# A change to a kernel

A Trainium2 kernel in Tile for eight cores. Each change is traced through the code before it is run; then its result is given, and at the end why.

## The inputs

From the reference program:

~~~python
kernel_name = 'mk_seq_preln_d1_jaxref_r8_a8c573'
_drawn_inputs = setup_float32
def setup_float32(seed: int=0):
    np.random.seed(seed)
    _w = jnp.asarray
    def _L0_attn_setup():
        import jax, jax.numpy as jnp
        import numpy as np
        B, T, E, H = (2, 256, 128, 16)
        D = E // H
        key = jax.random.key(0)
        k = jax.random.split(key, 6)
        return {'x': jax.random.normal(k[0], (B, T, E), dtype=jnp.float32), 'w_att_val': jax.random.normal(k[1], (H, D, D), dtype=jnp.float32) * (6.0 / D) ** 0.5, 'wv_w': jax.random.normal(k[2], (E, E), dtype=jnp.float32) * E ** (-0.5), 'wv_b': jnp.zeros((E,), dtype=jnp.float32), 'out_w': jax.random.normal(k[3], (E, E), dtype=jnp.float32) * E ** (-0.5), 'out_b': jnp.zeros((E,), dtype=jnp.float32)}
    _L0_attn_in = _L0_attn_setup()
    def _L0_ffn_setup():
        import jax, jax.numpy as jnp
        import numpy as np
        B, T, C, E, K, CAP, H = (8, 256, 128, 8, 2, 512, 512)
        key = jax.random.key(0)
        ks = jax.random.split(key, 6)
        s = 0.02
        return {'x': jax.random.normal(ks[0], (B, T, C), jnp.float32), 'rw1': s * jax.random.normal(ks[1], (C, H), jnp.float32), 'rb1': jnp.zeros((H,), jnp.float32), 'rw2': s * jax.random.normal(ks[2], (H, E), jnp.float32), 'rb2': jnp.zeros((E,), jnp.float32), 'ew1': s * jax.random.normal(ks[3], (E, C, H), jnp.float32), 'eb1': jnp.zeros((E, H), jnp.float32), 'ew2': s * jax.random.normal(ks[4], (E, H, C), jnp.float32), 'eb2': jnp.zeros((E, C), jnp.float32)}
    _L0_ffn_in = _L0_ffn_setup()
    _d = {'L0_attn_x': _L0_attn_in['x'], 'L0_attn_w_att_val': _L0_attn_in['w_att_val'], 'L0_attn_wv_w': _L0_attn_in['wv_w'], 'L0_attn_wv_b': _L0_attn_in['wv_b'], 'L0_attn_out_w': _L0_attn_in['out_w'], 'L0_attn_out_b': _L0_attn_in['out_b'], 'L0_ffn_rw1': _L0_ffn_in['rw1'], 'L0_ffn_rb1': _L0_ffn_in['rb1'], 'L0_ffn_rw2': _L0_ffn_in['rw2'], 'L0_ffn_rb2': _L0_ffn_in['rb2'], 'L0_ffn_ew1': _L0_ffn_in['ew1'], 'L0_ffn_eb1': _L0_ffn_in['eb1'], 'L0_ffn_ew2': _L0_ffn_in['ew2'], 'L0_ffn_eb2': _L0_ffn_in['eb2']}
    _x0 = _d['L0_attn_x']
    _d['L0_attn_x'] = jax.random.normal(jax.random.fold_in(jax.random.key(0), 1), (8, 512, 128), dtype=_x0.dtype)
    del _x0
    return _d
def setup_float32(seed=0):
    import zlib
    import numpy as np
    out = dict(_drawn_inputs(seed))
    spreads = {'L0_attn_wv_b': (0.0, 0.1),
     'L0_attn_out_b': (0.0, 0.1),
     'L0_ffn_rb1': (0.0, 0.1),
     'L0_ffn_rb2': (0.0, 0.1),
     'L0_ffn_eb1': (0.0, 0.757),
     'L0_ffn_eb2': (0.0, 0.1)}
    factors = {'L0_ffn_ew1': 2.693}
    for name, (base, spread) in spreads.items():
        noise = np.random.default_rng([zlib.crc32(name.encode()), seed]).standard_normal(out[name].shape)
        drawn = base * np.exp(spread * noise) if base else spread * noise
        out[name] = jnp.asarray(drawn.astype(out[name].dtype))
    for name, factor in factors.items():
        out[name] = (out[name] * factor).astype(out[name].dtype)
    return out
def setup_inputs():
    return {k: jnp.asarray(v).astype(jnp.bfloat16) for k, v in setup_float32(0).items()}
~~~

## The kernel

This version passes the check below.

~~~python
import numpy as np
import ml_dtypes
import concourse.bass as bass
import concourse.tile as tile
from concourse import mybir
from concourse.replica_groups import get_dma_mask_from_physical
from concourse.libnrt import CoreAddress, logical_to_physical_core_id
BF = mybir.dt.bfloat16
F32 = mybir.dt.float32
AF = mybir.ActivationFunctionType
OP = mybir.AluOpType
PSUM = bass.MemoryType.PSUM
def input_shard_spec():
    return {"L0_attn_x": (("core_a", "core_b", "hbm"), None, None)}
def kernel(tc, ins, outs):
    nc = tc.nc
    out = outs[0]
    x_d = ins["L0_attn_x"]
    NCH, NH, D, E, NE, HID = 4, 16, 8, 128, 8, 512
    cmat = np.zeros((128, 272), np.float32)
    cmat[:, 0:128] = np.eye(128)
    cmat[:, 128:256] = np.triu(np.ones((128, 128)), 1)
    cmat[:, 256:272] = np.kron(np.eye(16), np.ones((8, 1)))
    cmat_d = nc.inline_tensor(cmat.astype(ml_dtypes.bfloat16), name="cmat")
    rk = np.zeros((8, 8, 128), np.float32)
    for p in range(8):
        rk[p, :p, :] = 1.0
    rk_d = nc.inline_tensor(rk, name="rankmask")
    LIMIT = 75.0
    SCALE = 1.0 / float(np.sqrt(8.0))
    groups = [list(range(8))]
    with (
        tc.tile_pool(name="const", bufs=1) as cp,
        tc.tile_pool(name="pp", bufs=20) as pp,
        tc.tile_pool(name="hp", bufs=4) as hp,
        tc.tile_pool(name="wk", bufs=2) as wk,
        tc.tile_pool(name="sc", bufs=5, space=PSUM) as scp,
        tc.tile_pool(name="zp", bufs=1, space=PSUM) as zp,
        tc.tile_pool(name="mp", bufs=1, space=PSUM) as mp,
        tc.tile_pool(name="op", bufs=1, space=PSUM) as op_,
    ):
        xt = cp.tile([128, NCH, E], BF, name="xt")
        cm = cp.tile([128, 272], BF, name="cm")
        wbd = cp.tile([128, 4, 128], BF, name="wbd")
        wat = cp.tile([128, 8], BF, name="wat")
        wvn = cp.tile([128, 128], BF, name="wvn")
        won = cp.tile([128, 128], BF, name="won")
        wvb = cp.tile([128, 1], BF, name="wvb")
        outb = cp.tile([1, 128], BF, name="outb")
        rb2b = cp.tile([128, NE], BF, name="rb2b")
        wraw = cp.tile([128, 9, HID], BF, name="wraw")
        wlast = cp.tile([128, 9, HID], BF, name="wlast")
        w1 = cp.tile([128, 9, HID], BF, name="w1")
        w2 = cp.tile([128, NE, 4, E], BF, name="w2")
        rw2 = cp.tile([128, 4, NE], BF, name="rw2")
        b2b = cp.tile([128, NE, E], BF, name="b2b")
        rmask = cp.tile([8, 128], F32, name="rmask")
        ident, tri, blk = cm[:, 0:128], cm[:, 128:256], cm[:, 256:272]
        rw1_d, ew1_d = ins["L0_ffn_rw1"], ins["L0_ffn_ew1"]
        xpad = cp.tile([128, NCH, NH, 32], BF, name="xpad")
        nc.gpsimd.memset(wbd[:].bitcast(mybir.dt.uint32), 0)
        nc.gpsimd.memset(xpad[:].bitcast(mybir.dt.uint32), 0)
        nc.gpsimd.memset(xpad[:, :, :, 8:9], 1.0)
        nc.sync.dma_start(out=xt[:], in_=x_d.rearrange("b (p c) e -> p (b c) e", c=NCH))
        nc.scalar.dma_start(out=cm[:], in_=cmat_d[:])
        nc.scalar.dma_start(out=wvn[:], in_=ins["L0_attn_wv_w"][:, :])
        watt = ins["L0_attn_w_att_val"].rearrange("(g j) d e -> j d g e", j=4)
        for j in range(4):
            nc.sync.dma_start(out=wbd[32 * j:32 * j + 8, :, 32 * j:32 * j + 8], in_=watt[j])
        nc.sync.dma_start(out=wat[:], in_=ins["L0_attn_w_att_val"].rearrange("h d e -> (h d) e"))
        nc.sync.dma_start(out=won[:], in_=ins["L0_attn_out_w"][:, :])
        nc.sync.dma_start(out=wvb[:], in_=ins["L0_attn_wv_b"].rearrange("(p o) -> p o", o=1))
        nc.sync.dma_start(out=outb[:], in_=ins["L0_attn_out_b"].rearrange("(o e) -> o e", o=1))
        nc.sync.dma_start(out=wraw[:, 0, :], in_=rw1_d[:, :])
        nc.sync.dma_start(out=wlast[:, 0, :], in_=rw1_d[127:128, :].broadcast_to([128, HID]))
        nc.sync.dma_start(out=wraw[:, 1:9, :], in_=ew1_d.rearrange("e c h -> c e h"))
        nc.sync.dma_start(
            out=wlast[:, 1:9, :],
            in_=ew1_d[:, 127:128, :].rearrange("e c h -> c e h").broadcast_to([128, NE, HID]),
        )
        nc.sync.dma_start(out=rw2[:], in_=ins["L0_ffn_rw2"].rearrange("(j p) e -> p j e", p=128))
        nc.sync.dma_start(
            out=rb2b[:], in_=ins["L0_ffn_rb2"].rearrange("(o e) -> o e", o=1).broadcast_to([128, NE]))
        nc.sync.dma_start(out=w2[:], in_=ins["L0_ffn_ew2"].rearrange("e (j p) c -> p e j c", p=128))
        nc.sync.dma_start(
            out=b2b[:],
            in_=ins["L0_ffn_eb2"].rearrange("(o e) c -> o e c", o=1).broadcast_to([128, NE, E]),
        )
        nc.sync.dma_start(out=w1[127:128, 0, :], in_=ins["L0_ffn_rb1"].rearrange("(o h) -> o h", o=1))
        nc.sync.dma_start(out=w1[127:128, 1:9, :], in_=ins["L0_ffn_eb1"].rearrange("(o e) h -> o e h", o=1))
        pid = nc.sync.partition_id()
        nc.sync.dma_start(out=rmask[:], in_=rk_d[bass.ds(pid, 1)].rearrange("o r m -> (o r) m"))
        cnt_sb = cp.tile([1, 8], F32, name="cnt_sb")
        cnt_all = cp.tile([8, 8], F32, name="cnt_all")
        mine = [cp.tile([128, E], BF, name=f"mine{c}") for c in range(NCH)]
        fin = [cp.tile([128, 8, E], BF, name=f"fin{c}") for c in range(NCH)]
        dgs = [cp.tile([128, NE, 128], BF, name=f"dg{c}") for c in range(NCH)]
        ones_row = cp.tile([1, 128], BF, name="ones_row")
        ones_col = cp.tile([128, 1], BF, name="ones_col")
        eps = cp.tile([128, 1], F32, name="eps")
        vaug = cp.tile([128, NCH, NH, 9], BF, name="vaug")
        x2 = [cp.tile([128, 128], BF, name=f"x2_{i}") for i in range(2)]
        wz = cp.tile([128, 512], BF, name="wz")
        nc.vector.memset(wz[:], 0.0)
        nc.vector.memset(eps[:], 1e-5)
        mhalf = cp.tile([128, 1], F32, name="mhalf")
        nc.vector.memset(mhalf[:], -0.5)
        nc.vector.memset(ones_row[:], 1.0)
        nc.vector.memset(ones_col[:], 1.0)
        nc.gpsimd.memset(vaug[:, :, :, 8:9], 1.0)
        for i in range(2):
            nc.gpsimd.memset(x2[i][:, 127:128], 1.0)
        nc.scalar.preload_act_table_set("natural_log_exp_and_others")
        with tc.collective(replica_groups=groups, sems=5, shared_outs=[cnt_all[:]] + [f[:] for f in fin]) as cc, tc.manual_schedule():
            s_cnt, *s_fin = cc.sems
            st = wk.tile([128, NCH, 6], F32, name="st")
            mv = wk.tile([128, NCH, 2], F32, name="mv")
            for c in range(NCH):
                nc.vector.bn_stats(out=st[:, c, :], in_=xt[:, c, :])
            for c in range(NCH):
                nc.vector.bn_aggr(out=mv[:, c, :], in_=st[:, c, :])
            lnv = wk.tile([128, NCH], F32, name="lnv")
            rstd = wk.tile([128, NCH], F32, name="rstd")
            nc.scalar.activation(lnv[:], mv[:, :, 1], AF.Ln, bias=eps[:])
            nc.scalar.activation(rstd[:], lnv[:], AF.Exp, scale=-0.5)
            xn = cp.tile([128, NCH, E], BF, name="xn")
            for c in range(NCH):
                nc.vector.tensor_scalar(
                    out=xpad[:, c, :, 0:8], in0=xt[:, c, :].rearrange("p (h d) -> p h d", d=8),
                    scalar1=mv[:, c, 0:1], scalar2=rstd[:, c:c + 1], op0=OP.subtract, op1=OP.mult,
                )
            def norm_x(c):
                nc.vector.tensor_scalar(
                    out=xn[:, c, :], in0=xt[:, c, :], scalar1=mv[:, c, 0:1], scalar2=rstd[:, c:c + 1],
                    op0=OP.subtract, op1=OP.mult,
                )
            xg = cp.tile([128, 4, 512], BF, name="xg")
            xw = cp.tile([128, 4, 512], BF, name="xw")
            wvT = cp.tile([128, 128], BF, name="wvT")
            woT = cp.tile([128, 128], BF, name="woT")
            xT = cp.tile([128, 512], BF, name="xT")
            xres = cp.tile([128, NCH, E], F32, name="xres")
            cb = cp.tile([128, 128], F32, name="cb")
            x1 = cp.tile([128, NCH, E], F32, name="x1")
            x2T = cp.tile([128, NCH, 128], BF, name="x2T")
            yall = cp.tile([128, NCH, NE, E], BF, name="yall")
            mask = cp.tile([128, NCH, NE], BF, name="mask")
            gate = cp.tile([128, NCH, NE], F32, name="gate")
            lsa = cp.tile([128, NCH, NE], F32, name="lsa")
            mxa = cp.tile([128, NCH, NE], F32, name="mxa")
            ob = op_.tile([128, 512], F32, name="o")
            o_r = ob[:, 0:144].rearrange("p (h d) -> p h d", d=9)
            hop_a = ob[:, 144:208].bitcast(BF)
            hop_b = ob[:, 256:384]
            hop_c = ob[:, 384:392]
            def warm(n):
                t = mp.tile([128, 512], F32, name="m")
                for _ in range(n):
                    nc.tensor.matmul(t[:], lhsT=wz[:, 0:128], rhs=wz[:], start=True, stop=True)
            def group_t(g, t):
                for c in range(NCH):
                    nc.tensor.transpose(t[:, 128 * c:128 * c + 128], xpad[:, c, 4 * g:4 * g + 4, :], ident)
                nc.vector.tensor_copy(out=xg[:, g, :], in_=t)
            def xw_chunk(c, g0, g1, pool, name, act):
                t = pool.tile([128, 4, 128], F32, name=name)
                for g in range(g0, g1):
                    nc.tensor.matmul(
                        t[:, g, :], lhsT=wbd[:, g, :], rhs=xg[:, g, 128 * c:128 * c + 128], start=True, stop=True)
                gs, cs = slice(g0, g1), slice(128 * c, 128 * c + 128)
                if act:
                    nc.scalar.activation(xw[:, gs, cs], t[:, gs, :], AF.Copy)
                else:
                    nc.vector.tensor_copy(out=xw[:, gs, cs], in_=t[:, gs, :])
            pss, pts = {}, {}
            def burst(p, mid=None):
                c, g = divmod(p, 4)
                for j in range(4):
                    pss[4 * p + j] = scp.tile([128, 4, 128], F32, name="s")
                for js in ((0, 0), (1, 0), (2, 0), (0, 1), (1, 1), (2, 1), (0, 2), (1, 2), (2, 2), (3, 0),
                           (0, 3), (1, 3), (2, 3), (3, 1), (3, 2), (3, 3)):
                    j, s = js
                    if js == (3, 0) and mid:
                        mid()
                    nc.tensor.matmul(
                        pss[4 * p + j][:, s, :],
                        lhsT=xg[32 * j:32 * j + 32, g, 128 * s:128 * s + 128],
                        rhs=xw[32 * j:32 * j + 32, g, 128 * c:128 * c + 128],
                        start=True, stop=True,
                    )
            def expo(m):
                pt = pts[m] = pp.tile([128, 4, 128], BF, name="p")
                nc.scalar.activation(pt[:], pss.pop(m)[:], AF.Exp, scale=SCALE)
            def pv(m):
                h = m % 16
                pt = pts.pop(m)
                for s in range(4):
                    nc.tensor.matmul(
                        o_r[:, h, :], lhsT=pt[:, s, :], rhs=vaug[:, s, h, :], start=(s == 0), stop=(s == 3))
            wd = cp.tile([128, NH, 8], BF, name="wd")
            sq = cp.tile([128, 2, 512], BF, name="sq")
            nmax = cp.tile([16, 2], F32, name="nmax")
            ones16 = cp.tile([16, 1], F32, name="ones16")
            base = cp.tile([128, 1], F32, name="base")
            nc.gpsimd.memset(ones16[:], 1.0)
            nc.gpsimd.memset(base[:], float(np.exp(SCALE)))
            nc.gpsimd.tensor_tensor(
                out=wd[:], in0=wat[:].unsqueeze(1).broadcast_to([128, NH, 8]),
                in1=blk.unsqueeze(2).broadcast_to([128, NH, 8]), op=OP.mult)
            flag = cp.tile([1, 1], mybir.dt.int32, name="flag")
            flag_rv = []
            def check():
                nc.vector.tensor_tensor(out=sq[:, 0, :], in0=xT[:], in1=xT[:], op=OP.mult)
                t = zp.tile([128, 512], F32, name="z")
                nc.tensor.matmul(t[:], lhsT=wd[:].rearrange("p h d -> p (h d)"), rhs=xT[:], start=True, stop=True)
                nc.vector.tensor_copy(out=sq[:, 1, :], in_=t[:])
                nc.vector.tensor_tensor(out=sq[:, 1, :], in0=sq[:, 1, :], in1=sq[:, 1, :], op=OP.mult)
                yield
                for k in range(2):
                    t = (mp, zp)[k].tile([16, 512], F32, name="mz"[k])
                    nc.tensor.matmul(t[:], lhsT=blk, rhs=sq[:, k, :], start=True, stop=True)
                    nc.vector.reduce_max(out=nmax[:, k:k + 1], in_=t[:], axis=mybir.AxisListType.X)
                    yield
                over = wk.tile([16, 1], F32, name="over")
                nc.vector.tensor_scalar(
                    out=over[:], in0=nmax[:, 0:1], scalar1=nmax[:, 1:2], scalar2=(LIMIT / SCALE) ** 2,
                    op0=OP.mult, op1=OP.is_gt)
                t = mp.tile([1, 1], F32, name="m")
                nc.tensor.matmul(t[:], lhsT=over[:], rhs=ones16[:], start=True, stop=True)
                nc.vector.tensor_copy(out=flag[:], in_=t[:])
            def guard(chunks, redo, ring):
                if not flag_rv:
                    flag_rv.append(nc.values_load(flag[0:1, 0:1], engines=[
                        mybir.EngineType.PE, mybir.EngineType.DVE, mybir.EngineType.Pool]))
                with tc.If(flag_rv[0] != 0, preferred_fallthrough_block=True):
                    mxp = cp.tile([128, 4, 128], BF, name=f"mxp{chunks[0]}")
                    nc.vector.memset(mxp[:].bitcast(mybir.dt.uint32), 0)
                    n = 0
                    for c in chunks:
                        for g in range(4):
                            for j in range(4):
                                t = (mp, zp)[n % 2].tile([128, 512], F32, name="mz"[n % 2])
                                n += 1
                                nc.tensor.matmul(
                                    t[:], lhsT=xw[32 * j:32 * j + 32, g, 128 * c:128 * c + 128],
                                    rhs=xg[32 * j:32 * j + 32, g, :], start=True, stop=True)
                                nc.vector.reduce_max(
                                    out=mxp[:, g, 32 * j + 8:32 * j + 9], in_=t[:], axis=mybir.AxisListType.X)
                        t = mp.tile([128, 4, 128], BF, name="m")
                        for g in range(4):
                            nc.tensor.transpose(t[:, g, :], mxp[:, g, :], ident)
                        nc.vector.tensor_tensor(
                            out=xw[:, :, 128 * c:128 * c + 128], in0=xw[:, :, 128 * c:128 * c + 128], in1=t[:],
                            op=OP.subtract)
                    for m in ring + redo:
                        c, h = divmod(m, 16)
                        g, j = divmod(h, 4)
                        t = pss[m] if m in ring else (mp, zp)[m % 2].tile([128, 4, 128], F32, name="mz"[m % 2])
                        for s in range(4):
                            nc.tensor.matmul(
                                t[:, s, :], lhsT=xg[32 * j:32 * j + 32, g, 128 * s:128 * s + 128],
                                rhs=xw[32 * j:32 * j + 32, g, 128 * c:128 * c + 128], start=True, stop=True)
                        if m in redo:
                            sf = wk.tile([128, 512], F32, name="sf")
                            nc.vector.tensor_copy(out=sf[:], in_=t[:].rearrange("p s t -> p (s t)"))
                            nc.gpsimd.tensor_tensor(
                                out=pts[m][:].rearrange("p s t -> p (s t)"), in0=base[:].broadcast_to([128, 512]),
                                in1=sf[:], op=OP.pow)
            def post(c):
                rz = wk.tile([128, NH, 1], F32, name="rz")
                nc.vector.reciprocal(out=rz[:], in_=o_r[:, :, 8:9])
                on = wk.tile([128, NH, 8], BF, name="on")
                nc.vector.tensor_tensor(out=on[:], in0=o_r[:, :, 0:8], in1=rz[:].broadcast_to([128, NH, 8]), op=OP.mult)
                yield
                nc.tensor.transpose(hop_a, on[:].rearrange("p h d -> p (h d)"), ident)
                oT = wk.tile([128, 128], BF, name="oT")
                nc.vector.tensor_copy(out=oT[:], in_=hop_a)
                yield
                nc.tensor.matmul(hop_b, lhsT=oT[:], rhs=woT[:], start=True, stop=True)
                nc.vector.tensor_tensor(out=x1[:, c, :], in0=hop_b, in1=xres[:, c, :], op=OP.add)
                st2 = wk.tile([128, 6], F32, name="st2")
                mv2 = wk.tile([128, 2], F32, name="mv2")
                nc.vector.bn_stats(out=st2[:], in_=x1[:, c, :])
                nc.vector.bn_aggr(out=mv2[:], in_=st2[:])
                nc.vector.tensor_scalar(out=mv2[:, 1:2], in0=mv2[:, 1:2], scalar1=1e-5, scalar2=None, op0=OP.add)
                yield
                r2 = wk.tile([128, 1], F32, name="r2")
                nc.gpsimd.tensor_tensor(out=r2[:], in0=mv2[:, 1:2], in1=mhalf[:], op=OP.pow)
                xx = x2[c % 2]
                nc.vector.tensor_scalar(
                    out=xx[:, 0:127], in0=x1[:, c, 0:127], scalar1=mv2[:, 0:1], scalar2=r2[:],
                    op0=OP.subtract, op1=OP.mult,
                )
                yield
                nc.tensor.transpose(hop_a, xx[:], ident)
                nc.vector.tensor_copy(out=x2T[:, c, :], in_=hop_a)
                yield
                hr = wk.tile([128, 4, 128], BF, name="hr")
                if c < 3:
                    z = zp.tile([128, 4, 128], F32, name="z")
                    for j in range(4):
                        nc.tensor.matmul(z[:, j, :], lhsT=w1[:, 0, 128 * j:128 * j + 128], rhs=x2T[:, c, :], start=True, stop=True)
                    nc.vector.tensor_scalar(out=hr[:], in0=z[:], scalar1=0.0, scalar2=None, op0=OP.max)
                else:
                    for q in range(2):
                        z = scp.tile([128, 2, 128], F32, name="s")
                        for j in range(2):
                            jj = 2 * q + j
                            nc.tensor.matmul(z[:, j, :], lhsT=w1[:, 0, 128 * jj:128 * jj + 128], rhs=x2T[:, c, :], start=True, stop=True)
                        if q == 0:
                            nc.vector.tensor_scalar(out=hr[:, 0:2, :], in0=z[:], scalar1=0.0, scalar2=None, op0=OP.max)
                        else:
                            nc.scalar.activation(hr[:, 2:4, :], z[:], AF.Relu)
                yield
                for j in range(4):
                    nc.tensor.matmul(hop_c, lhsT=hr[:, j, :], rhs=rw2[:, j, :], start=(j == 0), stop=(j == 3))
                ls = lsa[:, c, :]
                nc.vector.tensor_tensor(out=ls, in0=hop_c, in1=rb2b[:], op=OP.add)
                mx = mxa[:, c, :]
                nc.vector.max(out=mx, in_=ls)
                nc.vector.tensor_scalar(out=mask[:, c, :], in0=ls, scalar1=mx[:, 1:2], scalar2=None, op0=OP.is_ge)
            def gates():
                df = wk.tile([128, NCH, NE], F32, name="df")
                nc.gpsimd.tensor_tensor(
                    out=df[:], in0=lsa[:], in1=mxa[:, :, 0:1].broadcast_to([128, NCH, NE]), op=OP.subtract)
                ex = wk.tile([128, NCH, NE], F32, name="ex")
                nc.scalar.activation(ex[:], df[:], AF.Exp)
                eg = wk.tile([128, NCH, NE], F32, name="eg")
                nc.gpsimd.tensor_tensor(out=eg[:], in0=ex[:], in1=mask[:], op=OP.mult)
                sm = wk.tile([128, NCH, 1], F32, name="sm")
                nc.vector.reduce_sum(out=sm[:], in_=eg[:], axis=mybir.AxisListType.X)
                rs = wk.tile([128, NCH, 1], F32, name="rs")
                nc.vector.reciprocal(out=rs[:], in_=sm[:])
                nc.gpsimd.tensor_tensor(
                    out=gate[:], in0=eg[:], in1=rs[:].broadcast_to([128, NCH, NE]), op=OP.mult)
            hhs, ys = {}, {}
            zs = {}
            yq = []
            def l1(i, pool, name, nw=0):
                c, e = divmod(i, 8)
                z = zs[i] = pool.tile([128, 4, 128], F32, name=name)
                for _ in range(nw):
                    nc.tensor.matmul(z[:, 0:3, :], lhsT=wz[:, 0:128], rhs=wz[:, 0:384], start=True, stop=True)
                for j in range(4):
                    nc.tensor.matmul(z[:, j, :], lhsT=w1[:, 1 + e, 128 * j:128 * j + 128], rhs=x2T[:, c, :], start=True, stop=True)
            def relu(i, act):
                hh = hhs[i] = hp.tile([128, 4, 128], BF, name="h")
                if act:
                    nc.scalar.activation(hh[:], zs.pop(i)[:], AF.Relu)
                else:
                    nc.vector.tensor_scalar(out=hh[:], in0=zs.pop(i)[:], scalar1=0.0, scalar2=None, op0=OP.max)
            def l2(i, pool, name):
                c, e = divmod(i, 8)
                if e % 4 == 0:
                    ys[c] = pool.tile([128, 4, E], F32, name=name)
                hh = hhs.pop(i)
                for j in range(4):
                    nc.tensor.matmul(ys[c][:, e % 4, :], lhsT=hh[:, j, :], rhs=w2[:, e, j, :], start=(j == 0), stop=(j == 3))
                if e % 4 == 3:
                    yq.append((c, e, ys[c]))
            def yevac():
                while yq:
                    c, e, y = yq.pop(0)
                    nc.vector.tensor_tensor(out=yall[:, c, e - 3:e + 1, :], in0=y[:], in1=b2b[:, e - 3:e + 1, :], op=OP.add)
            warm(8)
            twv = ob[:, 0:128].bitcast(BF)
            nc.tensor.transpose(twv[:, 0:128], wvn[:], ident)
            nc.tensor.transpose(twv[:, 128:256], won[:], ident)
            nc.vector.tensor_copy(out=wvT[:], in_=twv[:, 0:128])
            nc.vector.tensor_copy(out=woT[:], in_=twv[:, 128:256])
            group_t(0, scp.tile([128, 512], BF, name="s")[:])
            norm_x(0)
            xw_chunk(0, 0, 1, scp, "s", True)
            group_t(1, mp.tile([128, 512], BF, name="m")[:])
            burst(0)
            expo(0)
            xw_chunk(0, 1, 2, mp, "m", False)
            expo(1)
            tw = zp.tile([128, 512], F32, name="z")
            def warm_z(n):
                for _ in range(n):
                    nc.tensor.matmul(tw[:], lhsT=wz[:, 0:128], rhs=wz[:], start=True, stop=True)
            warm_z(1)
            group_t(2, mp.tile([128, 512], BF, name="m")[:])
            group_t(3, ob[:, 128:384].bitcast(BF))
            warm_z(1)
            norm_x(1)
            norm_x(2)
            norm_x(3)
            burst(1)
            xw_chunk(0, 2, 4, mp, "m", False)
            t = zp.tile([128, 512], BF, name="z")
            for c in range(NCH):
                nc.tensor.transpose(t[:, 128 * c:128 * c + 128], xn[:, c, :], ident)
            nc.vector.tensor_copy(out=xT[:], in_=t[:])
            chk = check()
            expo(2)
            tw = zp.tile([128, 512], F32, name="z")
            expo(3)
            expo(4)
            expo(5)
            burst(2)
            next(chk)
            next(chk)
            t = mp.tile([128, NCH, NH, 8], F32, name="m")
            for c in range(NCH):
                nc.tensor.matmul(t[:, c, :, :], lhsT=xT[:, 128 * c:128 * c + 128], rhs=wvT[:], start=True, stop=True)
            nc.vector.tensor_copy(out=vaug[:, :, :, 0:8], in_=t[:])
            def fold(i, eng):
                eng.tensor_tensor(
                    out=w1[0:127, i, :], in0=wraw[0:127, i, :], in1=wlast[0:127, i, :], op=OP.subtract)
            def setup_res():
                t = mp.tile([128, 128], F32, name="m")
                nc.tensor.matmul(t[:], lhsT=wvb[:].broadcast_to([128, 128]), rhs=woT[:], start=True, stop=False)
                nc.tensor.matmul(t[:], lhsT=ones_row[:], rhs=outb[:], start=False, stop=True)
                nc.vector.tensor_copy(out=cb[:], in_=t[:])
                for c in range(NCH):
                    nc.gpsimd.tensor_tensor(out=xres[:, c, :], in0=xt[:, c, :], in1=cb[:], op=OP.add)
                for i in (0, 2, 4, 6):
                    fold(i, nc.gpsimd)
                for c in range(NCH):
                    nc.gpsimd.memset(fin[c][:].bitcast(mybir.dt.uint32), 0)
            HOPS = (2, 4, 5, 10, 11, 14)
            gens = {}
            n1 = n2 = 0
            due = {}
            def hops(m, only):
                for c in list(gens):
                    d = m - 16 * (c + 1)
                    if d in HOPS and not only:
                        next(gens[c], None)
            npv = 0
            PV = {15: 6, 16: 11, 17: 16}
            for m in range(5, 64):
                j, p = m % 4, m // 4
                hops(m, True)
                if m + 1 < 64 and m != 15:
                    expo(m + 1)
                if m == 14:
                    expo(16)
                if j == 1 and 2 < p + 1 < 16:
                    burst(p + 1, (lambda: next(chk, None)) if m == 13 else None)
                while npv < PV.get(m, m if m > 17 and j in (0, 2) else 0):
                    pv(npv)
                    npv += 1
                if m in (17, 32, 48):
                    gens[m // 16 - 1] = post(m // 16 - 1)
                    next(gens[m // 16 - 1])
                hops(m, False)
                for i in due.pop(m, ()):
                    relu(i, False)
                yevac()
                if m in (15, 19, 21, 23, 25):
                    fold({15: 1, 19: 3, 21: 5, 23: 7, 25: 8}[m], nc.vector)
                if m == 15:
                    setup_res()
                if m == 9:
                    next(chk)
                if m in (11, 18, 22):
                    xw_chunk({11: 1, 18: 2, 22: 3}[m], 0, 4, zp, "z", False)
                if m == 14:
                    guard((0, 1), list(range(npv, m + 3)), list(range(m + 3, 4 * (p + 2))))
                if m == 25:
                    guard((2, 3), [], [])
                if 8 < m < 31 and j != 1 and m not in (9, 10, 11, 12, 14, 15, 16, 18, 22, 25):
                    warm(1)
                if j == 2 and n2 < n1 - 1:
                    l2(n2, mp, "m")
                    n2 += 1
                if j == 3 and m % 16 != 11 and 16 * (n1 // 8 + 1) + 15 <= m:
                    l1(n1, zp, "z", 1)
                    due.setdefault(min(63, m + 1), []).append(n1)
                    n1 += 1
            for i in due.pop(63, ()):
                relu(i, False)
            gen = post(3)
            pv(62)
            pv(63)
            next(gen)
            ybank = 0
            def start_unit(act):
                nonlocal n1
                l1(n1, scp, "s")
                relu(n1, act)
                n1 += 1
            def end_unit():
                nonlocal n2, ybank
                if n2 % 4 == 0:
                    ybank ^= 1
                l2(n2, *((zp, "z") if ybank else (mp, "m")))
                n2 += 1
            start_unit(True)
            while n2 < n1 - 1:
                end_unit()
            for n, flush in ((1, False), (3, True), (1, False), (1, False), (1, True), (0, False)):
                next(gen, None)
                for i in range(n):
                    if n1 < 24:
                        start_unit(True)
                        if i == 0 and flush:
                            yevac()
                        end_unit()
            cps = ob[0:1, 400:408]
            for c in range(NCH):
                nc.tensor.matmul(cps, lhsT=ones_col[:], rhs=mask[:, c, :], start=(c == 0), stop=(c == 3))
            nc.vector.tensor_copy(out=cnt_sb[:], in_=cps)
            gates()
            inc = cc.remote_dma_broadcast_einops(cnt_all[:], cnt_sb[:], remote_sem=s_cnt, repeat="R p c -> S (R p) c")
            cc.wait_inc(s_cnt, inc, acquire=[cnt_all[:]])
            po = ob[:, 0:32].rearrange("p (c e) -> p c e", e=8)
            for cq in range(NCH):
                nc.tensor.matmul(
                    po, lhsT=tri, rhs=mask[:, cq:cq + 1, :].broadcast_to([128, NCH, NE]), start=(cq == 0), stop=False,
                )
            for cq in range(NCH):
                for c in range(cq + 1, NCH):
                    nc.tensor.matmul(po[:, c, :], lhsT=ident, rhs=mask[:, cq, :], start=False, stop=False)
            while n2 < 32:
                if n1 < 32:
                    start_unit(n1 % 2 == 0)
                if n1 - n2 > 2 or n1 == 32:
                    end_unit()
                    yevac()
            nc.tensor.matmul(
                po, lhsT=rmask[:], rhs=cnt_all[:].unsqueeze(1).broadcast_to([8, NCH, NE]), start=False, stop=True)
            gk = wk.tile([128, NCH, NE], F32, name="gk")
            nc.vector.scalar_tensor_tensor(out=gk[:], in0=po, scalar=512.0, in1=gate[:], op0=OP.is_lt, op1=OP.mult)
            pfs = {}
            for c in range(NCH + 1):
                if c < NCH:
                    dg = dgs[c]
                    for e in range(NE):
                        if e % 8 in (2, 5, 7):
                            nc.scalar.activation(dg[:, e, :], ident, AF.Copy, scale=gk[:, c, e:e + 1])
                        else:
                            nc.vector.tensor_scalar(out=dg[:, e, :], in0=ident, scalar1=gk[:, c, e:e + 1], scalar2=None, op0=OP.mult)
                    ps = pfs[c] = scp.tile([128, E], F32, name="s")
                    for e in range(NE):
                        nc.tensor.matmul(ps[:], lhsT=dg[:, e, :], rhs=yall[:, c, e, :], start=(e == 0), stop=(e == NE - 1))
                if c:
                    nc.vector.tensor_tensor(out=mine[c - 1][:], in0=pfs[c - 1][:], in1=x1[:, c - 1, :], op=OP.add)
            for arm in tc.SwitchCoreId([mybir.EngineType.Pool], n=128):
                r = arm.logical % 8
                if r == 0:
                    total = 0
                    for q in range(1, 8):
                        sender = logical_to_physical_core_id(arm.logical + q, 0)
                        total += bin(get_dma_mask_from_physical(sender, arm.pa.phys)).count("1")
                    for c in range(NCH):
                        cc.wait_inc(s_fin[c], total, acquire=[fin[c][:]])
                else:
                    tp = logical_to_physical_core_id(arm.logical - r, 0)
                    tgt = CoreAddress.from_physical(tp)
                    for c in range(NCH):
                        cc.remote_dma(
                            fin[c][:, r, :], mine[c][:], remote_sem=s_fin[c],
                            pid=tgt.pnc, routing_id=tgt.rid,
                            dma_engine_mask=get_dma_mask_from_physical(arm.pa.phys, tp),
                        )
            ov = out.rearrange("b (p c) e -> p b c e", c=NCH)
            for c in range(NCH):
                nc.scalar.dma_start(out=ov[:, 0, c, :], in_=mine[c][:])
            for c in range(NCH):
                nc.sync.dma_start(out=ov[:, 1:8, c, :], in_=fin[c][:, 1:8, :])
~~~

## The check

Each version is built for the chip and then run in the instruction-level simulator with its race detector on. The run must end, and the outputs must be finite and agree with the reference within bounds. A version can fail by a data race, a semaphore race, a deadlock, NaN or inf, wrong values, a read of memory that it has not written, or a refusal by the build. The simulator fills memory that was never written with NaN and refuses most reads of bytes that still belong to an earlier tile. Tile gives a tile its slot at its first write; tiles of one tag take their slots in the order in which the code first writes them, while other ready work may be reordered; a deadlock over slots is found when the kernel is built.

## Change 1, to the kernel above

~~~diff
--- before.py
+++ after.py
@@ -130,7 +130,7 @@
                     scalar1=mv[:, c, 0:1], scalar2=rstd[:, c:c + 1], op0=OP.subtract, op1=OP.mult,
                 )
             def norm_x(c):
-                nc.vector.tensor_scalar(
+                (nc.gpsimd if c else nc.vector).tensor_scalar(
                     out=xn[:, c, :], in0=xt[:, c, :], scalar1=mv[:, c, 0:1], scalar2=rstd[:, c:c + 1],
                     op0=OP.subtract, op1=OP.mult,
                 )
@@ -209,7 +209,7 @@
             flag = cp.tile([1, 1], mybir.dt.int32, name="flag")
             flag_rv = []
             def check():
-                nc.vector.tensor_tensor(out=sq[:, 0, :], in0=xT[:], in1=xT[:], op=OP.mult)
+                nc.gpsimd.tensor_tensor(out=sq[:, 0, :], in0=xT[:], in1=xT[:], op=OP.mult)
                 t = zp.tile([128, 512], F32, name="z")
                 nc.tensor.matmul(t[:], lhsT=wd[:].rearrange("p h d -> p (h d)"), rhs=xT[:], start=True, stop=True)
                 nc.vector.tensor_copy(out=sq[:, 1, :], in_=t[:])
@@ -398,13 +398,15 @@
             expo(3)
             expo(4)
             expo(5)
+            next(chk)
             burst(2)
             next(chk)
             next(chk)
-            t = mp.tile([128, NCH, NH, 8], F32, name="m")
-            for c in range(NCH):
-                nc.tensor.matmul(t[:, c, :, :], lhsT=xT[:, 128 * c:128 * c + 128], rhs=wvT[:], start=True, stop=True)
-            nc.vector.tensor_copy(out=vaug[:, :, :, 0:8], in_=t[:])
+            def values():
+                t = mp.tile([128, NCH, NH, 8], F32, name="m")
+                for c in range(NCH):
+                    nc.tensor.matmul(t[:, c, :, :], lhsT=xT[:, 128 * c:128 * c + 128], rhs=wvT[:], start=True, stop=True)
+                nc.vector.tensor_copy(out=vaug[:, :, :, 0:8], in_=t[:])
             def fold(i, eng):
                 eng.tensor_tensor(
                     out=w1[0:127, i, :], in0=wraw[0:127, i, :], in1=wlast[0:127, i, :], op=OP.subtract)
@@ -439,6 +441,8 @@
                     expo(16)
                 if j == 1 and 2 < p + 1 < 16:
                     burst(p + 1, (lambda: next(chk, None)) if m == 13 else None)
+                if m == 13:
+                    values()
                 while npv < PV.get(m, m if m > 17 and j in (0, 2) else 0):
                     pv(npv)
                     npv += 1
@@ -454,14 +458,14 @@
                 if m == 15:
                     setup_res()
                 if m == 9:
-                    next(chk)
-                if m in (11, 18, 22):
-                    xw_chunk({11: 1, 18: 2, 22: 3}[m], 0, 4, zp, "z", False)
+                    xw_chunk(1, 0, 4, mp, "m", False)
+                if m in (18, 19):
+                    xw_chunk(m - 16, 0, 4, zp, "z", False)
                 if m == 14:
                     guard((0, 1), list(range(npv, m + 3)), list(range(m + 3, 4 * (p + 2))))
-                if m == 25:
+                if m == 21:
                     guard((2, 3), [], [])
-                if 8 < m < 31 and j != 1 and m not in (9, 10, 11, 12, 14, 15, 16, 18, 22, 25):
+                if 8 < m < 31 and j != 1 and m not in (9, 10, 11, 12, 14, 15, 16, 18, 19, 21):
                     warm(1)
                 if j == 2 and n2 < n1 - 1:
                     l2(n2, mp, "m")
~~~

### Trace

**Step 1. The diff, hunk by hunk.**
- `norm_x(c)`: c = 1, 2, 3 move from VectorE to GpSimd. They read `xt`, `mv`, `rstd` and write `xn[:, c, :]`.
- `check()`: the square into `sq[:, 0, :]` moves to GpSimd, with `xT` as both inputs.
- One more `next(chk)` stands before `burst(2)`. It touches tag "z" and `sq`.
- The value projection becomes `values()`: an "m" tile and `vaug[:, :, :, 0:8]`.
- `values()` is called at m == 13, after `burst(4)`.
- m == 9: `next(chk)` is replaced by `xw_chunk(1, 0, 4, mp, "m", False)`. Chunks 2 and 3 go to m = 18, 19 on "z". The second guard moves from m = 25 to 21, and the `warm` exclusion list follows.

**Step 2. Are the GpSimd operands legal?** `xn`, `xt`, `mv`, `rstd`, `xT` and `sq` come from `cp` or `wk`, both SBUF pools, so the Trainium skill's rule that GpSimd has no PSUM access is respected. The `xT` square reads the evacuated SBUF copy, not the PSUM tile `t`. The scalars `mv[:, c, 0:1]` and `rstd[:, c:c + 1]` are [128, 1] and both F32. The skill gives no explicit entry for `tensor_scalar` with two pointer scalars on GpSimd; nothing printed forbids subtract and mult there. A small doubt remains.

**Step 3. Is the new cross-engine data ordered?** `xn[:, 1..3, :]` is written by GpSimd and read by `nc.tensor.transpose(..., xn[:, c, :], ident)`. All are tile accesses, so the RAW edge and its semaphore are generated. `norm_x(0)` stays on VectorE and writes other columns. `sq[:, 0, :]` is written by GpSimd after VectorE's `tensor_copy(out=xT[:])` and read by the k = 0 matmul; both edges are tracked. `sq[:, 1, :]` stays with VectorE. GpSimd's queue holds the `wd` product, then three `norm_x`, then the square. None of those waits on anything later in that queue, since `xT` needs only the `norm_x` ahead of it.

**Step 4. Does the generator still run four segments in order?** The segments are: (1) squares, (2) k = 0, (3) k = 1, (4) `over` and `flag`. Now segment 1 precedes `burst(2)`, segments 2 and 3 follow it, and segment 4 runs from the `mid` call at m = 13, where `next(chk, None)` absorbs StopIteration. The removed call at m = 9 was the old segment 3. Four calls before, four after. `nmax[:, 0:1]` and `nmax[:, 1:2]` are both written before `over` reads them.

**Step 5. Can the single "z" and "m" slots close a cycle?** "z" order: the `xT` transposes (read by the `xT` copy), segment 1's product (read by the copy to `sq[:, 1, :]`), segment 3's sums (read by `reduce_max`), then chunk 2 at m = 18, chunk 3 at 19, the second guard at 21 and `post(0)`'s router at m = 27. The second `tw` is never written and takes no slot. "m" order: chunk 0 groups 2–3, segment 2, chunk 1 at m = 9, segment 4 at 13, `values()` at 13, then guard 0. Every reader is emitted before the next tile of its tag, so no slot waits on a later writer.

**Step 6. Can segment 1 ahead of `burst(2)` block TensorE?** Its matmul needs `xT` and `wd`, neither produced by `burst(2)`. The five "s" slots: two early tiles, then scores 0–3, 4–7, 8–11. Score 8 is tile 10 and reuses tile 5 (score 3); score 11 is tile 13 and reuses tile 8 (score 6). So its matmul, `(3, 0)`, waits for `expo(6)`, emitted at m = 5. That exponential needs `burst(1)` and a free "p" buffer out of 20, neither of which lies behind `burst(2)`. ScalarE proceeds and TensorE resumes. Segments 2 and 3 sit behind that point, and `expo(6)` does not need them. No cycle.

**Step 7. Are xw chunks written before their bursts?** Burst p is issued at m = 4(p − 1) + 1. Burst 4 (chunk 1) is at m = 13, chunk 1 at m = 9. Burst 8 (chunk 2) is at m = 29, written at 18; `xw_chunk(m - 16, ...)` gives 2. Burst 12 (chunk 3) is at m = 45, written at 19. Each call covers groups 0–3 of `xg`, all of which exist by then.

**Step 8. Do the guards see finished data?** Guard (0, 1) at m = 14 follows chunk 1 and the `flag` copy at 13. With npv = 0, redo is 0..16 and ring 17..19. `expo(15)` and `expo(16)` run at m = 14 ahead of it, and burst 4 made 16..19, so `pts` and `pss` hold these keys. Guard (2, 3) at m = 21 follows both chunks and precedes burst 8, so no score of chunk 2 or 3 predates the subtraction. Its ring and redo are empty. Could TensorE enter this conditional while burst 6, just before it, waits for an unemitted exponential? Burst 6's scores 24–27 are tiles 26–29 and reuse tiles 21–24, scores 19–22; `expo(22)` is emitted at the start of m = 21. It cannot.

**Step 9. Is `vaug` complete before its first reader?** `PV = {15: 6, ...}` and the default for m ≤ 17 is 0, so `pv(0)` is first issued at m = 15. `values()` at m = 13 writes columns 0:8, and the earlier memset wrote column 8. The four matmuls write disjoint 128-column pieces of one bank, each with `start=True, stop=True`. Clearing written-bits keeps data and no piece is accumulated on later, so nothing is lost.

**Step 10. Remaining neighbours.** `warm(1)` now runs at m = 22 and takes an "m" tile that nobody reads, after the guard's last "m" use. At m = 25, j = 1 still suppresses it. `post(0)` at m = 18, 20, 21 uses `ob`, a separate bank from "z" and "m". At m = 19, `fold(3, nc.vector)` touches only `w1`, `wraw` and `wlast`. No tile grows.

**Step 11. Weighing.** The riskiest new access is `vaug` being filled as late as m = 13; `PV = {15: 6, 16: 11, 17: 16}` closes it. The second guard's move is closed by m = 18, 19 < 21 < 29. What remains open is build acceptance of the GpSimd `tensor_scalar`, which the printed rules do not oppose. The forecast is a pass.

Verdict before the run: it passes the check (chance of passing: 88 in 100).

### Result

The version passed the check.

## Why change 1 passed

A near version read memory that it had not written, or went out of bounds:

~~~text
concourse.bass_interp.WorkerFailure: Worker process crashed during simulation: 1 (exit code 1), 2 (exit code 1), 3 (exit code 1), 4 (exit code 1), 5 (exit code 1), 6 (exit code 1), 7 (exit code 1), 8 (exit code 1)
Worker 1 raised RuntimeError: Attempt to read data for sbuf tensor xw_218 (id: 51) accessed memory that's uninitialized
(The other workers' errors are in this exception's `raised`, and on stderr.)
~~~

From that version to this one:

~~~diff
--- before.py
+++ after.py
@@ -131,5 +131,5 @@
                 )
             def norm_x(c):
-                nc.vector.tensor_scalar(
+                (nc.gpsimd if c else nc.vector).tensor_scalar(
                     out=xn[:, c, :], in0=xt[:, c, :], scalar1=mv[:, c, 0:1], scalar2=rstd[:, c:c + 1],
                     op0=OP.subtract, op1=OP.mult,
@@ -210,5 +210,5 @@
             flag_rv = []
             def check():
-                nc.vector.tensor_tensor(out=sq[:, 0, :], in0=xT[:], in1=xT[:], op=OP.mult)
+                nc.gpsimd.tensor_tensor(out=sq[:, 0, :], in0=xT[:], in1=xT[:], op=OP.mult)
                 t = zp.tile([128, 512], F32, name="z")
                 nc.tensor.matmul(t[:], lhsT=wd[:].rearrange("p h d -> p (h d)"), rhs=xT[:], start=True, stop=True)
@@ -399,4 +399,5 @@
             expo(4)
             expo(5)
+            next(chk)
             burst(2)
             next(chk)
@@ -443,5 +444,4 @@
                 if m == 13:
                     values()
-                    xw_chunk(1, 0, 4, zp, "z", False)
                 while npv < PV.get(m, m if m > 17 and j in (0, 2) else 0):
                     pv(npv)
@@ -459,5 +459,5 @@
                     setup_res()
                 if m == 9:
-                    next(chk)
+                    xw_chunk(1, 0, 4, mp, "m", False)
                 if m in (18, 19):
                     xw_chunk(m - 16, 0, 4, zp, "z", False)
~~~

The change re-times the write of `xw` chunk 1 (m = 11 in the kernel it starts from), and that write could most easily have broken it. `burst(p + 1, ...)` at m = 13 is `burst(4)`: `divmod(4, 4)` gives c = 1, g = 0, so its matmuls read `xw[32 * j:32 * j + 32, g, 128 * c:128 * c + 128]`, columns 128 to 255. Nothing but chunk 1 first writes those columns.

Here `xw_chunk(1, 0, 4, mp, "m", False)` under `if m == 9:` is issued four trips before that burst, so Tile sees a write and then a read and orders them.

The near version had `next(chk)` at m = 9 and called `xw_chunk(1, 0, 4, zp, "z", False)` under `if m == 13:`, after `burst(4)` and `values()`. Tile orders accesses as the code issues them; a write issued after a read cannot feed it. The message names `xw_218` as uninitialized but does not name the instruction; in the near version only the matmuls of `burst(4)` read columns of `xw` ahead of the first write of those columns. The added `next(chk)` before `burst(2)` keeps four generator steps once m = 9 serves chunk 1. The deciding rule comes from the code's issue order and the message.

Chunks 2 and 3, at m = 18 and 19, also precede bursts 8 and 12, at m = 29 and 45.

On a chip. No chip run of this version is shown, and a pass in the simulator leaves that open.

The trace in hindsight. The forecast was right. Step 7 decided it: chunk 1 at m = 9, `burst(4)` at m = 13. Step 5 is false where it lists "z" as segment 3's sums "then chunk 2 at m = 18": `guard((0, 1), ...)` at m = 14 also takes "z" tiles through `(mp, zp)[n % 2]` in between. Step 10 is false in "`post(0)` at m = 18, 20, 21 uses `ob`": the m = 21 segment computes `r2` and `xx` from SBUF and touches no part of `ob`. The slot arithmetic of steps 6 and 8 recounts correctly. The pass settles step 2's doubt: the build accepts the GpSimd `tensor_scalar` with two [128, 1] scalars.

To carry over. When the producer of a slice is moved to another trip of a software-pipelined loop, compute the trip of the first consumer of that slice and check that the producer is issued earlier, also within one trip.
